# A change to a kernel

A Trainium2 kernel in raw Bass. Each change is traced through the code before it is run; then its result is given, and at the end why.

## The inputs

From the reference program:

~~~python
kernel_name = 'mk_adj_preln_d4_adj_r2_6800c9'
~~~

The reference program's inputs, by name, type and shape:

~~~text
x: float32 [64, 128, 128]
adj: float32 [64, 128, 128]
nodemask: float32 [64, 128]
L0_gnn_weight: float32 [5, 128, 128]
L0_gnn_w_ih: float32 [384, 128]
L0_gnn_w_hh: float32 [384, 128]
L0_gnn_b_ih: float32 [384]
L0_gnn_b_hh: float32 [384]
L1_gnn_theta: float32 [128, 128]
L1_gnn_W_h: float32 [128, 128]
L1_gnn_W_t: float32 [128, 128]
L1_gnn_b_t: float32 [128]
L2_gnn_W1: float32 [5, 128, 256]
L2_gnn_b1: float32 [5, 256]
L2_gnn_W2: float32 [5, 256, 128]
L2_gnn_b2: float32 [5, 128]
L2_gnn_fusion_w: float32 [5]
L3_gnn_W: float32 [128, 128]
L3_gnn_b: float32 [128]
~~~

## The kernel

This version passes the check below. Parts that the changes do not touch are left out, as marked.

~~~python
import concourse.bass as bass
from concourse import mybir
from contextlib import ExitStack
LN_EPS = 1e-5
QUAD = 4
QUADS = 4
LAYERS = 5
GROUP_RUNS = [[(0, 25)], [(0, 9)], [(0, 1), (9, 15)], [(6, 9), (12, 15)], [(3, 6), (9, 12)]]
GROUP_GRAPHS = [4, 8, 16, 16, 16]
ZONE = 25
def graph_stack(nc, x, adj, nodemask, conv_w, w_ih, w_hh, b_ih, b_hh, theta, W_h, W_t, b_t,
                W1, b1, W2, b2, fusion_w, W3, b3, out):
    f32, f32r = mybir.dt.float32, mybir.dt.float32r
    ALU, ACT, AX = mybir.AluOpType, mybir.ActivationFunctionType, mybir.AxisListType
    B, N, D = x.shape
    RG = QUAD * QUADS
    HALF = RG // 2
    ROUNDS = B // RG
    STEPS = LAYERS * QUADS
    PRODUCED = STEPS + QUADS
    E = W1.shape[2]
    EH = E // 128
    NG = len(GROUP_RUNS)
    SIZE = [sum(b - a for a, b in runs) for runs in GROUP_RUNS]
    TILES = [(g, t * G, G, G * SIZE[g]) for g, G in enumerate(GROUP_GRAPHS) for t in range(RG // G)]
    TILES.sort(key=lambda tile: tile[1] + tile[2])
    NT = len(TILES)
    ctx = ExitStack()
    with ctx:
        ctx.enter_context(nc.allow_non_contiguous_dma("small transposed loads at the start"))
        def sb(name, shape, dt=f32):
            return ctx.enter_context(nc.sbuf_tensor(name, shape, dt))
        ident = sb("ident", [128, 128])
        neg_half, neg_one, eps_ln, eps_deg = (sb(n, [128, RG]) for n in ("neg_half", "neg_one", "eps_ln", "eps_deg"))
        top_ones = sb("top_ones", [128, 128])
        gmask = [sb(f"gmask{g}", [128, GROUP_GRAPHS[g]]) for g in range(NG)]
        mask_nat = sb("mask_nat", [B, 128])
        w3T = sb("w3T", [128, 128])
        mask_all = sb("mask_all", [128, B])
        whh_hi, whh_lo = sb("whh_hi", [128, 3, 128], f32r), sb("whh_lo", [128, 3, 128], f32r)
        wc_hi, wc_lo = sb("wc_hi", [128, LAYERS, 384], f32r), sb("wc_lo", [128, LAYERS, 384], f32r)
        bih, bhh, brz = sb("bih", [128, 3]), sb("bhh", [128, 3]), sb("brz", [128, 2])
        brz2 = sb("brz2", [128, 2])
        wl1 = sb("wl1", [128, 384])
        bt_bc, b3_bc = sb("bt_bc", [128, 128]), sb("b3_bc", [128, 128])
        w1_sb, w2_sb = sb("w1_sb", [128, NG, E]), sb("w2_sb", [128, NG, EH, 128])
        b1_sb, b2_sb = sb("b1_sb", [128, NG, EH]), sb("b2_sb", [128, NG])
        fw, fmax, fexp, fsum, finv, fshare = (sb(n, [128, NG if n in ("fw", "fexp", "fshare") else 1])
                                              for n in ("fw", "fmax", "fexp", "fsum", "finv", "fshare"))
        x_in = sb("x_in", [128, RG, 128])
        adj_in = sb("adj_in", [128, RG, 128])
        x_res = sb("x_res", [128, RG, 128])
        edge = sb("edge", [128, RG, 128])
        adjT = sb("adjT", [128, RG, 128])
        adjTI = sb("adjTI", [128, RG, 128])
# ... lines 56 to 67 left out
        hT = sb("hT", [128, RG, 128])
# ... lines 69 to 82 left out
        blocks0, blocks = sb("blocks0", [128, NT, 128]), sb("blocks", [128, NT, 128])
        normT = sb("normT", [128, NT, 128])
        packed = sb("packed", [128, NT, 128])
        sup1 = sb("sup1", [128, 2, E])
        hid = sb("hid", [128, 2, EH, 128])
        sup2 = sb("sup2", [128, 2, 128])
        conv2 = sb("conv2", [128, 2, 128])
        fused = sb("fused", [128, ZONE, RG])
        y = [hT[:, q * QUAD:(q + 1) * QUAD, :] for q in range(QUADS)]
        scaled = [packed[:, 4 * i:4 * i + QUAD, :] for i in range(2)]
        bank = [ctx.enter_context(nc.psum_tensor(f"bank{i}", [128, 512], f32)) for i in range(2)]
        quad_bank = ctx.enter_context(nc.psum_tensor("quad_bank", [128, 4, 512], f32))
        bank += [quad_bank[:, i, :] for i in range(4)]
        bank += [ctx.enter_context(nc.psum_tensor(f"bank{i}", [128, 512], f32)) for i in (6, 7)]
        T_BANK, G_BANK, R_BANK, Z_BANK, H_BANK, I_BANK, A_BANK, B_BANK = bank
        sem = {n: ctx.enter_context(nc.semaphore(n)) for n in (
            "weights_loaded", "late_weights_loaded", "x_loaded", "adj_loaded", "rows_loaded", "stored",
            "x_res_loaded", "adj_in_free", "rows_free", "pe_passed", "dve_passed",
            "cleared", "consts", "dve_setup", "dve_turns", "w_turned", "w_turned_read", "wc_made", "wc_hi_made", "setup_done", "fexp_done",
            "mask_round", "degs", "degs_eps", "norm1_ready", "dis_ready", "norms", "adj_turned", "adjT_ready", "adjTI_made",
            "adjT_scaled", "adjTI_scaled", "edge_ready",
            "group_sum", "group_safe", "group_pow", "blocks_half", "blocks_ready",
            "blocks_turned", "normT_ready",
            "h_new", "h_hi_new", "h_lo_new", "h_turned", "hn_ready", "g_made", "g_hi_ready",
            "g_lo_ready", "gates_r", "gates_h", "hb_ready", "gates_n", "gates_z", "r_ready", "z_ready",
            "rh_ready", "pre_ready", "n_ready", "hd_ready", "zd_ready",
# ... lines 109 to 115 left out
        for L in range(4):
            for n in ("stats", "mv", "var", "pow", "rstd", "xn", "turned", "h"):
                sem[f"ln{L}_{n}"] = ctx.enter_context(nc.semaphore(f"ln{L}_{n}"))
        def cols(q):
            return slice(q * QUAD, (q + 1) * QUAD)
        def per_graph(t, q):
            return t[:, cols(q)].unsqueeze(2).to_broadcast([128, QUAD, 128])
        def per_quad(t):
            return t[:].unsqueeze(1).to_broadcast([128, QUAD, 128])
        def quad(t):
            return t.rearrange("p (b d) -> p b d", b=QUAD)
        def turns(stages, units=QUADS):
            def turn_of(turn):
                for n in reversed(range(len(stages))):
                    if 0 <= turn - n < units and stages[n]:
                        stages[n](turn - n)
            return [lambda turn=turn: turn_of(turn) for turn in range(units + len(stages) - 1)]
        def pipelined(stages, units=QUADS):
            for turn in turns(stages, units):
                turn()
        def middle_layers(second_layer, turn_zone, grouped):
            begun = {ENDS: (), ENDS + 1: (0,), ENDS + 2: (1,), ENDS + 3: range(2, len(grouped))}
            for t in range(3, ENDS + QUADS):
                second_layer[t]()
                if t >= ENDS:
                    if turn_zone:
                        turn_zone(t - ENDS)
                    for u in begun[t]:
                        grouped[u]()
        def both(first, second):
            def work():
                first()
                second()
            return work
        def pause(engine, passed):
            engine.sem_inc(sem[passed], 1)
        def snap(engine, value):
            return value if isinstance(value, int) else engine.snap(value)
        def every_round(engine, work):
            work(0, False, True)
            with engine.Fori(1, ROUNDS - 1) as r:
                work(r, True, True)
            work(ROUNDS - 1, True, False)
# ... lines 159 to 163 left out
        LAST_LAYER_STEPS = 15
        ENDS = 7
        N_EARLY, N_LATE = 8, 13
# ... lines 167 to 170 left out
        def _(sp):
            def load_adjacency(r):
                for b in range(0, RG, HALF):
                    sp.dma_start(adj_in[:, b:b + HALF], adj[bass.ds(r * RG + b, HALF)].rearrange("b n m -> n b m")
                                 ).then_inc(sem["adj_loaded"], 16)
            def load_rows(r):
                for g, t, ra, ca in row_loads:
                    G, runs = GROUP_GRAPHS[g], GROUP_RUNS[g]
                    n0 = sum(b - a for a, b in runs[:ra])
                    m0 = sum(b - a for a, b in runs[:ca])
                    (na, nb), (ma, mb) = runs[ra], runs[ca]
                    sp.dma_start(rows[g][n0 * G:(n0 + nb - na) * G, t, m0:m0 + mb - ma],
                                 adj[bass.ds(r * RG + t * G, G), na:nb, ma:mb].rearrange("b n m -> n b m")
                                 ).then_inc(sem["rows_loaded"], 16)
            def load_x(r):
                for b in range(0, RG, HALF):
                    sp.dma_start(x_in[:, b:b + HALF], x[bass.ds(r * RG + b, HALF)].rearrange("b n d -> n b d")
                                 ).then_inc(sem["x_loaded"], 16)
            load_x(0)
            w = sem["weights_loaded"]
# ... lines 191 to 200 left out
            w = sem["late_weights_loaded"]
# ... lines 202 to 210 left out
            def store_round(done):
                for q in range(QUADS):
                    sp.wait_ge(sem["out_ready"], done * QUADS + (q + 1 - QUADS))
                    sp.dma_start(out[bass.ds(done * RG + (q * QUAD - RG), QUAD)].rearrange("b n d -> n b d"),
                                 x_res[:, cols(q), :]).then_inc(sem["stored"], 16)
# ... lines 216 to 223 left out
                sp.wait_ge(sem["stored"], r * (16 * QUADS) + 16)
# ... lines 225 to 232 left out
            sp.wait_ge(sem["stored"], 16 + 16 * QUADS * ROUNDS)
        @block.tensor
        def _(pe):
            def turn_adjacency(r, q):
                dst = (A_BANK, B_BANK)[q % 2]
                pe.wait_ge(sem["adj_loaded"], r * 32 + 32)
                if q >= 2:
                    pe.wait_ge(sem["adjT_ready"], r * QUADS + q - 1)
                for j in range(QUAD):
                    last = nc.tensor.transpose(dst[:, j * 128:(j + 1) * 128], adj_in[:, q * QUAD + j, :], ident[:])
                last.then_inc(sem["adj_turned"], 1)
                if q == QUADS - 1:
                    pe.wait_ge(sem["adj_turned"], r * QUADS + QUADS)
                    pe.sem_inc(sem["adj_in_free"], 1)
            def turn_first_norm(r, q, after_adjacency=True):
                pe.wait_ge(sem["ln0_xn"], r * QUADS + q + 1)
                if q >= 2:
                    pe.wait_ge(sem["h_new"], r * PRODUCED + q - 1)
                elif after_adjacency:
                    pe.wait_ge(sem["adjT_ready"], r * QUADS + (QUADS - 1 + q))
                for j in range(QUAD):
                    last = nc.tensor.transpose((A_BANK, B_BANK)[q % 2][:, j * 128:(j + 1) * 128],
                                               xn0[:, q * QUAD + j, :], ident[:])
                last.then_inc(sem["ln0_turned"], 1)
            def turn_blocks(r, before):
                if before:
                    pe.wait_ge(sem["l3_scaled"], r * QUADS)
                pe.wait_ge(sem["adjT_ready"], r * QUADS + QUADS)
                pe.wait_ge(sem["blocks_ready"], r + 1)
                for k, (g, b0, G, n) in enumerate(TILES):
                    half, at = BLOCK_AT[k]
                    last = nc.tensor.transpose((A_BANK, B_BANK)[half][0:n, at:at + n], blocks[0:n, k, 0:n], ident[0:n, 0:n])
                last.then_inc(sem["blocks_turned"], 1)
            def turn_h(new, s):
                pe.wait_ge(sem["h_new"], new)
                for j in range(QUAD):
                    last = nc.tensor.transpose(T_BANK[:, j * 128:(j + 1) * 128], h[s][:, j * 128:(j + 1) * 128], ident[:])
                last.then_inc(sem["h_turned"], 1)
            def aggregate(step, s):
                pe.wait_ge(sem["hn_ready"], step + 1)
                for j in range(QUAD):
                    last = nc.tensor.matmul(G_BANK[:, j * 128:(j + 1) * 128], hn[s % 2][:, j, :],
                                            edge[:, s * QUAD + j, :], start=True, stop=True)
                last.then_inc(sem["g_made"], 1)
            def split_matmul(dst, w_hi, w_lo, m_hi, m_lo, start, stop):
                nc.tensor.matmul(dst[:], w_hi, m_hi, start=start, stop=False)
                nc.tensor.matmul(dst[:], w_lo, m_hi, start=False, stop=False)
                return nc.tensor.matmul(dst[:], w_hi, m_lo, start=False, stop=stop)
            def step_of(steps, new, n, following=True, middle=None):
# ... lines 282 to 296 left out
                ch, cl = wc_hi[:, layer, :], wc_lo[:, layer, :]
                split_matmul(R_BANK, ch[:, 0:128], cl[:, 0:128], g_hi[k][:], g_lo[k][:], False, True).then_inc(sem["gates_r"], 1)
                pe.wait_ge(sem["pre_ready"], steps + n + 1)
                split_matmul(I_BANK, ch[:, 256:384], cl[:, 256:384], g_hi[k][:], g_lo[k][:], True, True).then_inc(sem["gates_n"], 1)
                split_matmul(Z_BANK, ch[:, 128:256], cl[:, 128:256], g_hi[k][:], g_lo[k][:], False, True).then_inc(sem["gates_z"], 1)
            pe.wait_ge(sem["consts"], 1)
            pe.wait_ge(sem["weights_loaded"], 16 * N_EARLY)
            for i in range(3):
                nc.tensor.transpose(bank[2][:, i * 128:(i + 1) * 128], wih_nat[:, i, :], ident[:])
# ... lines 306 to 310 left out
            nc.tensor.transpose(bank[5][:, 128:256], w3_nat[:], ident[:])
            nc.tensor.transpose(bank[5][:, 256:256 + B], mask_nat[:], ident[0:B, 0:B]).then_inc(sem["w_turned"], 1)
            for q in range(QUADS):
                turn_first_norm(0, q, False)
# ... lines 315 to 321 left out
            def last_layer(done):
                middle, after = [None] * STEPS, [None] * STEPS
                def number(q):
                    return done * QUADS + (q + 1 - QUADS)
                def back(q):
                    if q == 0:
                        pe.wait_ge(sem["l2_added"], done * NT)
                    if q >= 2:
                        pe.wait_ge(sem["l2_out"], number(q - 2))
                    for j in range(QUAD):
                        last = nc.tensor.transpose((A_BANK, B_BANK)[q % 2][0:ZONE, j * 128:(j + 1) * 128], fused[:, :, q * QUAD + j], ident[:])
                    last.then_inc(sem["l2_back"], 1)
                def turn(q):
                    pe.wait_ge(sem["ln3_xn"], number(q))
                    if q:
                        pe.wait_ge(sem["ln3_h"], number(q - 1))
                    else:
                        pe.wait_ge(sem["l2_out"], number(QUADS - 1))
                    for j in range(QUAD):
                        last = nc.tensor.transpose(B_BANK[:, j * 128:(j + 1) * 128], xn[:, q * QUAD + j, :], ident[:])
                    last.then_inc(sem["ln3_turned"], 1)
                def linear(q):
                    pe.wait_ge(sem["ln3_h"], number(q))
                    if q:
                        pe.wait_ge(sem["l3_y"], number(q - 1))
                    for j in range(QUAD):
                        nc.tensor.matmul(A_BANK[:, j * 128:(j + 1) * 128], hT[:, q * QUAD + j, :], w3T[:],
                                         start=True, stop=False)
                        last = nc.tensor.matmul(A_BANK[:, j * 128:(j + 1) * 128], top_ones[:], b3_bc[:],
                                                start=False, stop=True)
                    last.then_inc(sem["l3_lin"], 1)
                def aggregate_last(q):
                    if q == 0:
                        pe.wait_ge(sem["adjTI_scaled"], number(QUADS - 1))
                        pe.wait_ge(sem["ln3_h"], number(QUADS - 1))
                    if q == 1:
                        pe.wait_ge(sem["l3_y"], number(QUADS - 1))
                    if q >= 2:
                        pe.wait_ge(sem["l3_scaled"], number(q - 2))
                    pe.wait_ge(sem["l3_y"], number(q))
                    for j in range(QUAD):
                        last = nc.tensor.matmul((B_BANK, A_BANK)[q % 2][:, j * 128:(j + 1) * 128], adjTI[:, q * QUAD + j, :], y[q][:, j, :],
                                                start=True, stop=True)
                    last.then_inc(sem["l3_agg"], 1)
# ... lines 366 to 372 left out
            def round_of_products(r, before, following):
                quads = snap(pe, r * QUADS)
                def turn_norm(L, q, dst):
                    pe.wait_ge(sem[f"ln{L}_xn"], quads + q + 1)
                    if q:
                        pe.wait_ge(sem[f"ln{L}_h"], quads + q)
                    for j in range(QUAD):
                        last = nc.tensor.transpose(dst[:, j * 128:(j + 1) * 128], xn[:, q * QUAD + j, :], ident[:])
                    last.then_inc(sem[f"ln{L}_turned"], 1)
                def turn_out(q):
                    pe.wait_ge(sem["h_new"], r * PRODUCED + STEPS + q + 1)
                    if q >= 2:
                        pe.wait_ge(sem["l1_x"], quads + q - 1)
                    elif q == 0:
                        pe.wait_ge(sem["normT_ready"], r + 1)
                    for j in range(QUAD):
                        last = nc.tensor.transpose((A_BANK, B_BANK)[q % 2][:, j * 128:(j + 1) * 128],
                                                   h[q][:, j * 128:(j + 1) * 128], ident[:])
                    last.then_inc(sem["l1_turned"], 1)
                def l1_linear(q):
                    if q == 0:
                        pe.wait_ge(sem["late_weights_loaded"], 16 * N_LATE)
                    pe.wait_ge(sem["ln1_h"], quads + q + 1)
                    if q == 0:
                        pe.wait_ge(sem["r_ready"], r * STEPS + STEPS + 1)
                    else:
                        pe.wait_ge(sem["l1_f_hom"], quads + q)
                    for j in range(QUAD):
                        last = nc.tensor.matmul(R_BANK[:, j * 128:(j + 1) * 128], hT[:, q * QUAD + j, :], wl1[:, 0:128],
                                                start=True, stop=True)
                    last.then_inc(sem["l1_hom_lin"], 1)
                    if q == 0:
                        pe.wait_ge(sem["z_ready"], r * STEPS + STEPS + 1)
                    else:
                        pe.wait_ge(sem["l1_gate"], quads + q)
                    for j in range(QUAD):
                        nc.tensor.matmul(Z_BANK[:, j * 128:(j + 1) * 128], hT[:, q * QUAD + j, :], wl1[:, 256:384],
                                         start=True, stop=False)
                        last = nc.tensor.matmul(Z_BANK[:, j * 128:(j + 1) * 128], top_ones[:], bt_bc[:],
                                                start=False, stop=True)
                    last.then_inc(sem["l1_gate_lin"], 1)
                    if q < 2:
                        pe.wait_ge(sem["hb_ready" if q == 0 else "pre_ready"], r * STEPS + STEPS + 1)
                    else:
                        pe.wait_ge(sem["l1_mix"], quads + q - 1)
                    for j in range(QUAD):
                        last = nc.tensor.matmul((H_BANK, I_BANK)[q % 2][:, j * 128:(j + 1) * 128], hT[:, q * QUAD + j, :],
                                                wl1[:, 128:256], start=True, stop=True)
                    last.then_inc(sem["l1_het_lin"], 1)
                def l1_aggregate(q):
                    if q == 0:
                        pe.wait_ge(sem["adjT_scaled"], quads + QUADS)
                    else:
                        pe.wait_ge(sem["l1_diff"], quads + q)
                    pe.wait_ge(sem["l1_f_hom"], quads + q + 1)
                    for j in range(QUAD):
                        last = nc.tensor.matmul(G_BANK[:, j * 128:(j + 1) * 128], adjT[:, q * QUAD + j, :],
                                                f_hom[:, q % 2, j * 128:(j + 1) * 128], start=True, stop=True)
                    last.then_inc(sem["l1_agg"], 1)
# ... lines 432 to 450 left out
                def turn_zone(q):
                    pe.wait_ge(sem["ln2_xn"], quads + q + 1)
                    pause(pe, "pe_passed")
                    for j in range(QUAD):
                        b = q * QUAD + j
                        last = nc.tensor.transpose(T_BANK[:, b * ZONE:(b + 1) * ZONE], xn[0:ZONE, b, :],
                                                   ident[0:ZONE, 0:ZONE])
                    last.then_inc(sem["zone_turned"], 1)
                tiles = snap(pe, r * NT)
                def l2_support(k):
                    g, b0, G, n = TILES[k]
                    pe.wait_ge(sem["packed_ready"], tiles + k + 1)
                    nc.tensor.matmul(R_BANK[0:n, 0:E], packed[:, k, 0:n], w1_sb[:, g, :],
                                     start=True, stop=True).then_inc(sem["l2_sup1"], 1)
                def l2_hidden(k):
                    g, b0, G, n = TILES[k]
                    pe.wait_ge(sem["l2_sup1_read"], tiles + k + 1)
                    for e in range(EH):
                        last = nc.tensor.matmul(Z_BANK[:, e * 128:e * 128 + n], sup1[0:n, k % 2, e * 128:(e + 1) * 128],
                                                normT[0:n, k, 0:n], start=True, stop=True)
                    last.then_inc(sem["l2_hid"], 1)
                def l2_support2(k):
                    g, b0, G, n = TILES[k]
                    pe.wait_ge(sem["l2_hid_read"], tiles + k + 1)
                    for e in range(EH):
                        last = nc.tensor.matmul(H_BANK[0:n, 0:128], hid[:, k % 2, e, 0:n], w2_sb[:, g, e, :],
                                                start=(e == 0), stop=(e == EH - 1))
                    last.then_inc(sem["l2_sup2"], 1)
                def l2_conv2(k):
                    g, b0, G, n = TILES[k]
                    pe.wait_ge(sem["l2_sup2_read"], tiles + k + 1)
                    if k:
                        pe.wait_ge(sem["l2_conv2_read"], tiles + k)
                    nc.tensor.matmul(I_BANK[:, 0:n], sup2[0:n, k % 2, :], normT[0:n, k, 0:n],
                                     start=True, stop=True).then_inc(sem["l2_conv2"], 1)
# ... lines 486 to 490 left out
                    def begin_aggregate():
                        pe.wait_ge(sem["edge_ready"], quads + (QUADS + 1))
                        aggregate(r * STEPS + STEPS, 0)
# ... lines 494 to 503 left out
        def _(act):
            def norm_relu(L, r, q, src, dst, parts=128, graphs=range(QUAD)):
                i = 0 if L == 0 else 1
                if graphs[0] == 0:
                    act.wait_ge(sem[f"ln{L}_rstd"], r * QUADS + q + 1)
                for j in graphs:
                    b = q * QUAD + j
                    last = nc.scalar.activation(dst[0:parts, j, :], src[0:parts, b, :], ACT.Relu,
                                                bias=shift[i][0:parts, b:b + 1], scale=rstd[i][0:parts, b:b + 1])
                if graphs[-1] == QUAD - 1:
                    last.then_inc(sem[f"ln{L}_xn"], 1)
            def first_h(r, q):
                act.wait_ge(sem["ln0_turned"], r * QUADS + q + 1)
                nc.scalar.activation(h[q][:], (A_BANK, B_BANK)[q % 2][:], ACT.Copy).then_inc(sem["h_new"], 1)
            def read_adjacency(r, q):
                act.wait_ge(sem["adj_turned"], r * QUADS + q + 1)
                nc.scalar.activation(adjT[:, cols(q), :], quad((A_BANK, B_BANK)[q % 2][:, :]), ACT.Copy
                                     ).then_inc(sem["adjT_ready"], 1)
            def read_blocks(r, tiles):
                if tiles[0] == 0:
                    act.wait_ge(sem["blocks_turned"], r + 1)
                for k in tiles:
                    n, (half, at) = TILES[k][3], BLOCK_AT[k]
                    last = nc.scalar.activation(normT[0:n, k, 0:n], (A_BANK, B_BANK)[half][0:n, at:at + n],
                                                ACT.Copy, scale=dinv[0:n, k:k + 1])
                if tiles[-1] == NT - 1:
                    last.then_inc(sem["normT_ready"], 1)
            def turned_h(step, s):
                act.wait_ge(sem["h_turned"], step + 1)
                nc.scalar.activation(hn[s % 2][:], quad(T_BANK[:, :]), ACT.Copy).then_inc(sem["hn_ready"], 1)
            def aggregate_hi(step, s):
                act.wait_ge(sem["g_made"], step + 1)
                nc.scalar.activation(g_hi[s % 2][:], G_BANK[:], ACT.Copy).then_inc(sem["g_hi_ready"], 1)
# ... lines 537 to 565 left out
                def normalise(q, graphs):
                    norm_relu(3, done - 1, q, x_res, xn[:, cols(q), :], graphs=graphs)
                def read_norm(q):
                    act.wait_ge(sem["ln3_turned"], done * QUADS + (q + 1 - QUADS))
                    nc.scalar.activation(hT[:, cols(q), :], quad(B_BANK[:, :]), ACT.Copy).then_inc(sem["ln3_h"], 1)
                def read_linear(q):
                    act.wait_ge(sem["l3_lin"], done * QUADS + (q + 1 - QUADS))
                    nc.scalar.activation(y[q], quad(A_BANK[:, :]), ACT.Copy).then_inc(sem["l3_y"], 1)
# ... lines 574 to 580 left out
            def round_of_activations(r, before, following):
                quads = snap(act, r * QUADS)
                def turned_norm(L, q):
                    act.wait_ge(sem[f"ln{L}_turned"], quads + q + 1)
                    nc.scalar.activation(hT[:, cols(q), :], quad(T_BANK[:, :]), ACT.Copy).then_inc(sem[f"ln{L}_h"], 1)
                def l1_read_linear(q):
                    k = q % 2
                    act.wait_ge(sem["l1_hom_lin"], quads + q + 1)
                    if q >= 2:
                        act.wait_ge(sem["l1_mix"], quads + q - 1)
                    nc.scalar.activation(f_hom[:, k, :], R_BANK[:], ACT.Copy).then_inc(sem["l1_f_hom"], 1)
                    act.wait_ge(sem["l1_gate_lin"], quads + q + 1)
                    nc.scalar.activation(gate_th[k][:], Z_BANK[:], ACT.Tanh, scale=0.5).then_inc(sem["l1_gate"], 1)
                def l1_exp(q):
                    k = q % 2
                    act.wait_ge(sem["l1_mix"], quads + q + 1)
                    nc.scalar.activation(neg[k][:], mix[k][:], ACT.Relu, scale=-1.0).then_inc(sem["l1_neg"], 1)
                    act.wait_ge(sem["l1_neg"], quads + q + 1)
                    if q >= 2:
                        act.wait_ge(sem["l1_elu"], quads + q - 1)
                    nc.scalar.activation(ex[k][:], quad(neg[k][:, :]), ACT.Exp, scale=-1.0).then_inc(sem["l1_exp"], 1)
# ... lines 602 to 614 left out
                        def norm_graph(q=b // QUAD, j=b % QUAD):
                            norm_relu(0, r + 1, q, x_in, xn0[:, cols(q), :], graphs=[j])
# ... lines 617 to 639 left out
                def read_support(k):
                    n = TILES[k][3]
                    act.wait_ge(sem["l2_sup1"], tiles + k + 1)
                    nc.scalar.activation(sup1[0:n, k % 2, :], R_BANK[0:n, 0:E], ACT.Copy).then_inc(sem["l2_sup1_read"], 1)
                def read_hidden(k):
                    g, b0, G, n = TILES[k]
                    act.wait_ge(sem["l2_hid"], tiles + k + 1)
                    for e in range(EH):
                        last = nc.scalar.activation(hid[:, k % 2, e, 0:n], Z_BANK[:, e * 128:e * 128 + n], ACT.Relu,
                                                    bias=b1_sb[:, g, e:e + 1])
                    last.then_inc(sem["l2_hid_read"], 1)
                act.wait_ge(sem["late_weights_loaded"], 16 * N_LATE)
                grouped = turns([read_support, read_hidden, None, None], NT)
                if following:
# ... lines 654 to 662 left out
                for piece in early[k] + late[k]:
                    piece()
        @block.gpsimd
        def _(pool):
            nc.gpsimd.memset(neg_half[:], -0.5)
            nc.gpsimd.memset(neg_one[:], -1.0)
            nc.gpsimd.memset(eps_ln[:], LN_EPS)
            nc.gpsimd.memset(eps_deg[:], 1e-6)
            nc.gpsimd.memset(deg2[:], 1.0)
            nc.gpsimd.memset(top_ones[:], 1.0)
            nc.gpsimd.memset(ident[:], 0.0).then_inc(sem["cleared"], 1)
            pool.wait_ge(sem["cleared"], 1)
            nc.gpsimd.affine_select(out=top_ones[:], in_=top_ones[:], compare_op=ALU.is_equal, fill=0.0, base=0,
                                    pattern=[[0, 128]], channel_multiplier=1)
            nc.gpsimd.affine_select(out=ident[:], in_=ident[:], compare_op=ALU.not_equal, fill=1.0, base=0,
                                    pattern=[[-1, 128]], channel_multiplier=1).then_inc(sem["consts"], 1)
            pool.wait_ge(sem["consts"], 1)
            pool.sem_inc(sem["stored"], 16)
            for n in ("hb_ready", "r_ready", "z_ready", "pre_ready"):
                pool.sem_inc(sem[n], 1)
            def power(L, r, q):
                c, i = cols(q), 0 if L == 0 else 1
                pool.wait_ge(sem[f"ln{L}_mv"], r * QUADS + q + 1)
                nc.gpsimd.tensor_tensor(var_eps[i][:, c], mv[i][:, c, 1], eps_ln[:, c], ALU.add)
                nc.gpsimd.tensor_tensor(neg_mean[i][:, c], mv[i][:, c, 0], neg_one[:, c], ALU.mult).then_inc(sem[f"ln{L}_var"], 1)
                pool.wait_ge(sem[f"ln{L}_var"], r * QUADS + q + 1)
                nc.gpsimd.tensor_tensor(rstd[i][:, c], var_eps[i][:, c], neg_half[:, c], ALU.pow).then_inc(sem[f"ln{L}_pow"], 1)
                pool.wait_ge(sem[f"ln{L}_pow"], r * QUADS + q + 1)
                nc.gpsimd.tensor_tensor(shift[i][:, c], neg_mean[i][:, c], rstd[i][:, c], ALU.mult).then_inc(sem[f"ln{L}_rstd"], 1)
            def group_power(r):
                pool.wait_ge(sem["group_safe"], r + 1)
                nc.gpsimd.tensor_tensor(deg_pow[:], deg_safe[:], neg_half[:, 0:NT], ALU.pow).then_inc(sem["group_pow"], 1)
            def low_half(new, s):
                pool.wait_ge(sem["h_hi_new"], new + 1)
                nc.gpsimd.tensor_tensor(h_lo[s][:], h[s][:], h_hi[s][:].bitcast(f32), ALU.subtract).then_inc(sem["h_lo_new"], 1)
            for q in range(QUADS):
                power(0, 0, q)
            for q in range(QUADS):
                low_half(q, q)
            def round_of_small_work(r, before, following):
                quads = snap(pool, r * QUADS)
                def mask_of_round():
                    nc.gpsimd.tensor_copy(mask_r[:], mask_all[:, bass.ds(r * RG, RG)]).then_inc(sem["mask_round"], 1)
                def add_identity(q):
                    pool.wait_ge(sem["adjT_ready"], quads + q + 1)
                    nc.gpsimd.tensor_tensor(adjTI[:, cols(q), :], adjT[:, cols(q), :],
                                            per_quad(ident), ALU.add).then_inc(sem["adjTI_made"], 1)
                def second_layer_degrees():
                    pool.wait_ge(sem["degs"], r * QUADS + QUADS)
                    nc.gpsimd.tensor_tensor(degs1[:], deg1[:], eps_deg[:], ALU.add)
                    nc.gpsimd.tensor_scalar(degs3[:], deg3[:], 1.0, 1e-8, ALU.add, ALU.add).then_inc(sem["degs_eps"], 1)
                    pool.wait_ge(sem["degs_eps"], r + 1)
                    nc.gpsimd.tensor_tensor(norm1[:], degs1[:], neg_half[:], ALU.pow).then_inc(sem["norm1_ready"], 1)
                def last_layer_degrees():
                    nc.gpsimd.tensor_tensor(dis[:], degs3[:], neg_half[:], ALU.pow).then_inc(sem["dis_ready"], 1)
                    pool.wait_ge(sem["dis_ready"], r + 1)
                    nc.gpsimd.tensor_tensor(dis_mask[:], dis[:], mask_r[:], ALU.mult).then_inc(sem["norms"], 1)
                def scale_adjT(q):
                    pool.wait_ge(sem["norm1_ready"], r + 1)
                    nc.gpsimd.tensor_tensor(adjT[:, cols(q), :], adjT[:, cols(q), :], per_graph(norm1, q),
                                            ALU.mult).then_inc(sem["adjT_scaled"], 1)
                def scale_adjTI(q):
                    pool.wait_ge(sem["adjTI_made"], quads + q + 1)
                    nc.gpsimd.tensor_tensor(adjTI[:, cols(q), :], adjTI[:, cols(q), :], per_graph(dis, q),
                                            ALU.mult).then_inc(sem["adjTI_scaled"], 1)
                def clear_fused():
                    nc.gpsimd.memset(fused[:], 0.0).then_inc(sem["fused_zero"], 1)
                second_layer = turns([lambda q: power(1, r, q), None, None, None, None, None,
                                      lambda q: power(2, r, q)])
# ... lines 732 to 764 left out
        def _(dve):
            def graph_stats(L, q, src, parts=128):
                i = 0 if L == 0 else 1
                for j in range(QUAD):
                    last = nc.vector.bn_stats(stats[i][0:parts, q * QUAD + j, :], src[0:parts, q * QUAD + j, :])
                last.then_inc(sem[f"ln{L}_stats"], 1)
            def mean_variance(L, r, q, parts=128):
                i = 0 if L == 0 else 1
                dve.wait_ge(sem[f"ln{L}_stats"], r * QUADS + q + 1)
                pause(dve, "dve_passed")
                for j in range(QUAD):
                    last = nc.vector.bn_aggr(mv[i][0:parts, q * QUAD + j, :], stats[i][0:parts, q * QUAD + j, :])
                last.then_inc(sem[f"ln{L}_mv"], 1)
            def norm_stats(L, r, q, src, parts=128):
                graph_stats(L, q, src, parts)
                mean_variance(L, r, q, parts)
            def edges(r, q):
                if q == 0:
                    dve.wait_ge(sem["adj_loaded"], r * 32 + 32)
                nc.vector.tensor_scalar(edge[:, cols(q), :], adj_in[:, cols(q), :], 0.0, None,
                                        ALU.not_equal).then_inc(sem["edge_ready"], 1)
            def degrees_abs(q):
                nc.vector.tensor_reduce(out=deg1[:, cols(q)], in_=adj_in[:, cols(q), :], op=ALU.add, axis=AX.X,
                                        apply_absolute_value=True)
            def degrees(r, q):
                nc.vector.tensor_reduce(out=deg3[:, cols(q)], in_=adj_in[:, cols(q), :], op=ALU.add, axis=AX.X
                                        ).then_inc(sem["degs"], 1)
                if q == QUADS - 1:
                    dve.wait_ge(sem["degs"], r * QUADS + QUADS)
                    dve.sem_inc(sem["adj_in_free"], 1)
            def group_degrees(r):
                dve.wait_ge(sem["rows_loaded"], (r + 1) * (16 * len(row_loads)))
                for k, (g, b0, G, n) in enumerate(TILES):
                    last = nc.vector.reduce_sum(deg2[0:n, k:k + 1], rows[g][0:n, b0 // G, :], axis=AX.X)
                last.then_inc(sem["group_sum"], 1)
                dve.wait_ge(sem["group_sum"], 3 * r + 1)
                nc.vector.tensor_scalar(deg_zero[:], deg2[:], -1.0, None, ALU.is_equal)
                nc.vector.tensor_scalar(deg_some[:], deg2[:], -1.0, None, ALU.not_equal).then_inc(sem["group_sum"], 1)
                dve.wait_ge(sem["group_sum"], 3 * r + 2)
                nc.vector.scalar_tensor_tensor(deg_safe[:], deg2[:], 1.0, deg_zero[:], ALU.add, ALU.add).then_inc(sem["group_safe"], 1)
            def group_norms(r):
                dve.wait_ge(sem["group_pow"], r + 1)
                nc.vector.tensor_tensor(dinv[:], deg_pow[:], deg_some[:], ALU.mult).then_inc(sem["group_sum"], 1)
                dve.wait_ge(sem["group_sum"], 3 * r + 3)
            def group_blocks(r, half):
                for k, (g, b0, G, n) in list(enumerate(TILES))[(NT // 2) * half:NT // 2 if half == 0 else NT]:
                    m = SIZE[g]
                    last = nc.vector.scalar_tensor_tensor(
                        blocks0[0:n, k, 0:n].rearrange("p (m b) -> p m b", b=G),
                        rows[g][0:n, b0 // G, :].unsqueeze(2).to_broadcast([n, m, G]), dinv[0:n, k:k + 1],
                        gmask[g][0:n, :].unsqueeze(1).to_broadcast([n, m, G]), ALU.mult, ALU.mult)
                last.then_inc(sem["blocks_half"], 1)
            def group_identity(r, half):
                dve.wait_ge(sem["blocks_half"], 2 * r + 1 + half)
                if half:
                    dve.sem_inc(sem["rows_free"], 1)
                for k, (g, b0, G, n) in list(enumerate(TILES))[(NT // 2) * half:NT // 2 if half == 0 else NT]:
                    last = nc.vector.scalar_tensor_tensor(blocks[0:n, k, 0:n], ident[0:n, 0:n], dinv[0:n, k:k + 1],
                                                          blocks0[0:n, k, 0:n], ALU.mult, ALU.add)
                if half:
                    last.then_inc(sem["blocks_ready"], 1)
            def split_h(new, s):
                dve.wait_ge(sem["h_new"], new + 1)
                nc.vector.tensor_copy(h_hi[s][:], h[s][:]).then_inc(sem["h_hi_new"], 1)
            def aggregate_lo(step, s):
                dve.wait_ge(sem["g_hi_ready"], step + 1)
                nc.vector.tensor_tensor(g_lo[s % 2][:], G_BANK[:], g_hi[s % 2][:].bitcast(f32),
                                        ALU.subtract).then_inc(sem["g_lo_ready"], 1)
            def step_of(steps, new, n, following=True, beside=()):
                s, k = n % QUADS, n % 2
                if following:
# ... lines 836 to 846 left out
                dve.wait_ge(sem["n_ready"], steps + n + 1)
                nc.vector.tensor_tensor(hd[k][:], h[s][:], gn[k][:], ALU.subtract).then_inc(sem["hd_ready"], 1)
                dve.wait_ge(sem["hd_ready"], steps + n + 1)
                dve.wait_ge(sem["z_ready"], steps + n + 2)
                nc.vector.scalar_tensor_tensor(zd[k][:], gz[k][:], 1.0, hd[k][:], ALU.add, ALU.mult).then_inc(sem["zd_ready"], 1)
                dve.wait_ge(sem["zd_ready"], steps + n + 1)
                nc.vector.scalar_tensor_tensor(h[s][:], zd[k][:], 0.5, gn[k][:], ALU.mult, ALU.add).then_inc(sem["h_new"], 1)
                if n < STEPS - QUADS:
                    split_h(new + QUADS + n, s)
            dve.wait_ge(sem["x_loaded"], 32)
            for q in range(QUADS):
                norm_stats(0, 0, q, x_in)
            dve.wait_ge(sem["weights_loaded"], 16 * N_EARLY)
            dve.wait_ge(sem["consts"], 1)
            nc.vector.tensor_tensor(brz2[:], bih[:, 0:2], bhh[:, 0:2], ALU.add).then_inc(sem["dve_turns"], 1)
            for g, G in enumerate(GROUP_GRAPHS):
                n = G * SIZE[g]
# ... lines 864 to 875 left out
            nc.vector.tensor_tensor(whh_lo[:], bank[3][:, 0:384].rearrange("e (g c) -> e g c", g=3),
                                    whh_hi[:].bitcast(f32), ALU.subtract).then_inc(sem["w_turned_read"], 1)
            nc.vector.tensor_reduce(out=fmax[:], in_=fw[:], op=ALU.max, axis=AX.X, negate=True).then_inc(sem["dve_setup"], 1)
            for q in range(QUADS):
                split_h(q, q)
# ... lines 881 to 895 left out
                def grouped_residual(q):
                    dve.wait_ge(sem["l2_back"], done * QUADS + (q + 1 - QUADS))
                    nc.vector.tensor_tensor(x_res[0:ZONE, cols(q), :], quad((A_BANK, B_BANK)[q % 2][:, :])[0:ZONE],
                                            x_res[0:ZONE, cols(q), :], ALU.add).then_inc(sem["l2_out"], 1)
                def stats_of(q):
                    dve.wait_ge(sem["l2_out"], done * QUADS + (q + 1 - QUADS))
                    graph_stats(3, q, x_res)
                def scale(q):
                    dve.wait_ge(sem["l3_agg"], done * QUADS + (q + 1 - QUADS))
                    if q == 0:
                        dve.wait_ge(sem["norms"], done)
                    nc.vector.tensor_tensor(scaled[q % 2], quad((B_BANK, A_BANK)[q % 2][:, :]), per_graph(dis_mask, q),
                                            ALU.mult).then_inc(sem["l3_scaled"], 1)
                def finish(q):
                    dve.wait_ge(sem["l3_scaled"], done * QUADS + (q + 1 - QUADS))
                    nc.vector.scalar_tensor_tensor(x_res[:, cols(q), :], scaled[q % 2], 0.0, x_res[:, cols(q), :],
                                                   ALU.max, ALU.add).then_inc(sem["out_ready"], 1)
# ... lines 913 to 919 left out
            def round_of_elementwise(r, before, following):
                quads = snap(dve, r * QUADS)
                def next_stats(q):
                    if q == 0:
                        dve.wait_ge(sem["x_loaded"], r * 32 + 64)
                    graph_stats(0, q, x_in)
                def l1_residual(q):
# ... lines 927 to 938 left out
                def l1_gate(q):
# ... lines 940 to 948 left out
                    dve.wait_ge(sem["l1_het_lin"], quads + q + 1)
                    nc.vector.tensor_tensor(diff[k][:], agg_n[k][:], het[:], ALU.subtract).then_inc(sem["l1_diff"], 1)
                    dve.wait_ge(sem["l1_diff"], quads + q + 1)
                    nc.vector.scalar_tensor_tensor(gated[k][:], gate_th[k][:], 1.0, diff[k][:], ALU.add, ALU.mult
# ... lines 953 to 958 left out
                def l1_finish(q):
                    k = q % 2
                    dve.wait_ge(sem["l1_exp"], quads + q + 1)
                    nc.vector.scalar_tensor_tensor(gated[k][:], mix[k][:], 0.0, ex[k][:, :, :].rearrange("p b d -> p (b d)"),
                                                   ALU.max, ALU.add).then_inc(sem["l1_elu"], 1)
                    dve.wait_ge(sem["l1_elu"], quads + q + 1)
                    nc.vector.scalar_tensor_tensor(x_res[:, cols(q), :], quad(gated[k][:, :]), -1.0, x_res[:, cols(q), :],
                                                   ALU.add, ALU.add).then_inc(sem["l1_out"], 1)
                    dve.wait_ge(sem["l1_out"], quads + q + 1)
                    norm_stats(2, r, q, x_res, ZONE)
                second_layer = turns([l1_residual, None, None, None, l1_gate, None, l1_finish, None])
                gap, after = last_layer(r) if before else ([()] * STEPS, [()] * STEPS)
                for q in range(QUADS):
                    if not before:
                        gap[q], after[q] = (lambda q=q: degrees_abs(q),), (lambda q=q: degrees(r, q),)
                    if following:
                        gap[5 + q] += (lambda q=q: next_stats(q),)
                        after[5 + q] += (lambda q=q: mean_variance(0, r + 1, q),)
                after[6] += (lambda: group_degrees(r),)
                after[8] += (lambda: group_norms(r),)
                for half in range(2):
                    gap[9 + half] += (lambda half=half: group_blocks(r, half),)
                    after[9 + half] += (lambda half=half: group_identity(r, half),)
                for k in range(3):
                    after[17 + k] += (second_layer[k],)
                aggregate_lo(r * STEPS, 0)
                for k in range(STEPS):
                    step_of(r * STEPS, r * PRODUCED, k, k + 1 < STEPS, gap[k])
# ... lines 987 to 989 left out
                def read_support2(k):
                    n = TILES[k][3]
                    dve.wait_ge(sem["l2_sup2"], tiles + k + 1)
                    nc.vector.tensor_copy(sup2[0:n, k % 2, :], H_BANK[0:n, 0:128]).then_inc(sem["l2_sup2_read"], 1)
                def add_group(k):
                    g, b0, G, n = TILES[k]
                    dve.wait_ge(sem["l2_conv2"], tiles + k + 1)
                    nc.vector.tensor_scalar(conv2[:, k % 2, 0:n], I_BANK[:, 0:n], b2_sb[:, g:g + 1], 0.0,
                                            ALU.add, ALU.max).then_inc(sem["l2_conv2_read"], 1)
                    dve.wait_ge(sem["l2_conv2_read"], tiles + k + 1)
                    if k:
# ... lines 1001 to 1010 left out
                    last.then_inc(sem["l2_added"], 1)
                dve.wait_ge(sem["late_weights_loaded"], 16 * N_LATE)
                grouped = turns([None, None, read_support2, add_group], NT)
                if following:
# ... lines 1015 to 1025 left out
_INS = ['x', 'adj', 'nodemask', 'L0_gnn_weight', 'L0_gnn_w_ih', 'L0_gnn_w_hh', 'L0_gnn_b_ih', 'L0_gnn_b_hh',
        'L1_gnn_theta', 'L1_gnn_W_h', 'L1_gnn_W_t', 'L1_gnn_b_t', 'L2_gnn_W1', 'L2_gnn_b1', 'L2_gnn_W2',
        'L2_gnn_b2', 'L2_gnn_fusion_w', 'L3_gnn_W', 'L3_gnn_b']
def kernel(**inputs):
# ... lines 1030 to 1034 left out
    for name in _INS:
        a = np.ascontiguousarray(inputs[name])
        arrays[f"in_{name}"] = a
        args.append(nc.dram_tensor(f"in_{name}", a.shape, mybir.dt.from_np(a.dtype), kind="ExternalInput").ap())
    shape = tuple(inputs["x"].shape)
    args.append(nc.dram_tensor("out_x", shape, mybir.dt.float32, kind="ExternalOutput").ap())
# ... lines 1041 to 1044 left out
~~~

## The check

Each version is built for the chip and then run in the instruction-level simulator with its race detector on. The run must end, and the outputs must be finite and agree with the reference within bounds. A version can fail by a data race, a semaphore race, a deadlock, NaN or inf, wrong values, a read of memory that it has not written, or a refusal by the build. The simulator fills memory that was never written with NaN and refuses most reads of bytes that still belong to an earlier tile.

## Change 1, to the kernel above

~~~diff
--- before.py
+++ after.py
@@ -32,7 +32,6 @@
             return ctx.enter_context(nc.sbuf_tensor(name, shape, dt))
         ident = sb("ident", [128, 128])
         neg_half, neg_one, eps_ln, eps_deg = (sb(n, [128, RG]) for n in ("neg_half", "neg_one", "eps_ln", "eps_deg"))
-        top_ones = sb("top_ones", [128, 128])
         gmask = [sb(f"gmask{g}", [128, GROUP_GRAPHS[g]]) for g in range(NG)]
         mask_nat = sb("mask_nat", [B, 128])
         w3T = sb("w3T", [128, 128])
@@ -43,6 +42,8 @@
         brz2 = sb("brz2", [128, 2])
         wl1 = sb("wl1", [128, 384])
         bt_bc, b3_bc = sb("bt_bc", [128, 128]), sb("b3_bc", [128, 128])
+        bias_rows = sb("bias_rows", [128, 2, 128], f32r)
+        ones_r = sb("ones_r", [128, 128], f32r)
         w1_sb, w2_sb = sb("w1_sb", [128, NG, E]), sb("w2_sb", [128, NG, EH, 128])
         b1_sb, b2_sb = sb("b1_sb", [128, NG, EH]), sb("b2_sb", [128, NG])
         fw, fmax, fexp, fsum, finv, fshare = (sb(n, [128, NG if n in ("fw", "fexp", "fshare") else 1])
@@ -89,6 +90,7 @@
         conv2 = sb("conv2", [128, 2, 128])
         fused = sb("fused", [128, ZONE, RG])
         y = [hT[:, q * QUAD:(q + 1) * QUAD, :] for q in range(QUADS)]
+        bias_hi, bias_low = packed[:, 0:2, :], packed[:, 2:4, :]
         scaled = [packed[:, 4 * i:4 * i + QUAD, :] for i in range(2)]
         bank = [ctx.enter_context(nc.psum_tensor(f"bank{i}", [128, 512], f32)) for i in range(2)]
         quad_bank = ctx.enter_context(nc.psum_tensor("quad_bank", [128, 4, 512], f32))
@@ -96,7 +98,7 @@
         bank += [ctx.enter_context(nc.psum_tensor(f"bank{i}", [128, 512], f32)) for i in (6, 7)]
         T_BANK, G_BANK, R_BANK, Z_BANK, H_BANK, I_BANK, A_BANK, B_BANK = bank
         sem = {n: ctx.enter_context(nc.semaphore(n)) for n in (
-            "weights_loaded", "late_weights_loaded", "x_loaded", "adj_loaded", "rows_loaded", "stored",
+            "weights_loaded", "late_weights_loaded", "bias_rows_made", "x_loaded", "adj_loaded", "rows_loaded", "stored",
             "x_res_loaded", "adj_in_free", "rows_free", "pe_passed", "dve_passed",
             "cleared", "consts", "dve_setup", "dve_turns", "w_turned", "w_turned_read", "wc_made", "wc_hi_made", "setup_done", "fexp_done",
             "mask_round", "degs", "degs_eps", "norm1_ready", "dis_ready", "norms", "adj_turned", "adjT_ready", "adjTI_made",
@@ -122,6 +124,8 @@
             return t[:, cols(q)].unsqueeze(2).to_broadcast([128, QUAD, 128])
         def per_quad(t):
             return t[:].unsqueeze(1).to_broadcast([128, QUAD, 128])
+        def bias_row(i):
+            return bias_rows[:, i, :].unsqueeze(1).to_broadcast([128, QUAD, 128])
         def quad(t):
             return t.rearrange("p (b d) -> p b d", b=QUAD)
         def turns(stages, units=QUADS):
@@ -344,11 +348,10 @@
                     pe.wait_ge(sem["ln3_h"], number(q))
                     if q:
                         pe.wait_ge(sem["l3_y"], number(q - 1))
-                    for j in range(QUAD):
-                        nc.tensor.matmul(A_BANK[:, j * 128:(j + 1) * 128], hT[:, q * QUAD + j, :], w3T[:],
-                                         start=True, stop=False)
-                        last = nc.tensor.matmul(A_BANK[:, j * 128:(j + 1) * 128], top_ones[:], b3_bc[:],
-                                                start=False, stop=True)
+                    nc.tensor.matmul(A_BANK[:], ones_r[:], bias_row(1), start=True, stop=False)
+                    for j in range(QUAD):
+                        last = nc.tensor.matmul(A_BANK[:, j * 128:(j + 1) * 128], hT[:, q * QUAD + j, :], w3T[:],
+                                                start=False, stop=j == QUAD - 1)
                     last.then_inc(sem["l3_lin"], 1)
                 def aggregate_last(q):
                     if q == 0:
@@ -392,6 +395,7 @@
                 def l1_linear(q):
                     if q == 0:
                         pe.wait_ge(sem["late_weights_loaded"], 16 * N_LATE)
+                        pe.wait_ge(sem["bias_rows_made"], 4)
                     pe.wait_ge(sem["ln1_h"], quads + q + 1)
                     if q == 0:
                         pe.wait_ge(sem["r_ready"], r * STEPS + STEPS + 1)
@@ -405,11 +409,10 @@
                         pe.wait_ge(sem["z_ready"], r * STEPS + STEPS + 1)
                     else:
                         pe.wait_ge(sem["l1_gate"], quads + q)
-                    for j in range(QUAD):
-                        nc.tensor.matmul(Z_BANK[:, j * 128:(j + 1) * 128], hT[:, q * QUAD + j, :], wl1[:, 256:384],
-                                         start=True, stop=False)
-                        last = nc.tensor.matmul(Z_BANK[:, j * 128:(j + 1) * 128], top_ones[:], bt_bc[:],
-                                                start=False, stop=True)
+                    nc.tensor.matmul(Z_BANK[:], ones_r[:], bias_row(0), start=True, stop=False)
+                    for j in range(QUAD):
+                        last = nc.tensor.matmul(Z_BANK[:, j * 128:(j + 1) * 128], hT[:, q * QUAD + j, :], wl1[:, 256:384],
+                                                start=False, stop=j == QUAD - 1)
                     last.then_inc(sem["l1_gate_lin"], 1)
                     if q < 2:
                         pe.wait_ge(sem["hb_ready" if q == 0 else "pre_ready"], r * STEPS + STEPS + 1)
@@ -669,11 +672,8 @@
             nc.gpsimd.memset(eps_ln[:], LN_EPS)
             nc.gpsimd.memset(eps_deg[:], 1e-6)
             nc.gpsimd.memset(deg2[:], 1.0)
-            nc.gpsimd.memset(top_ones[:], 1.0)
             nc.gpsimd.memset(ident[:], 0.0).then_inc(sem["cleared"], 1)
             pool.wait_ge(sem["cleared"], 1)
-            nc.gpsimd.affine_select(out=top_ones[:], in_=top_ones[:], compare_op=ALU.is_equal, fill=0.0, base=0,
-                                    pattern=[[0, 128]], channel_multiplier=1)
             nc.gpsimd.affine_select(out=ident[:], in_=ident[:], compare_op=ALU.not_equal, fill=1.0, base=0,
                                     pattern=[[-1, 128]], channel_multiplier=1).then_inc(sem["consts"], 1)
             pool.wait_ge(sem["consts"], 1)
@@ -823,6 +823,22 @@
                                                           blocks0[0:n, k, 0:n], ALU.mult, ALU.add)
                 if half:
                     last.then_inc(sem["blocks_ready"], 1)
+            def make_bias_rows():
+                dve.wait_ge(sem["late_weights_loaded"], 16 * N_LATE)
+                nc.vector.tensor_scalar(ones_r[:], ident[:], 0.0, 1.0, ALU.mult, ALU.add)
+                nc.vector.tensor_copy(bias_hi[:, 0].bitcast(f32r), bt_bc[:])
+                nc.vector.tensor_copy(bias_hi[:, 1].bitcast(f32r), b3_bc[:]).then_inc(sem["bias_rows_made"], 1)
+                dve.wait_ge(sem["bias_rows_made"], 1)
+                for i, b in enumerate((bt_bc, b3_bc)):
+                    last = nc.vector.tensor_tensor(bias_low[:, i], b[:], bias_hi[:, i], ALU.subtract)
+                last.then_inc(sem["bias_rows_made"], 1)
+                dve.wait_ge(sem["bias_rows_made"], 2)
+                nc.vector.tensor_scalar(bias_low, bias_low, ident[:, 1:2], None, ALU.mult).then_inc(sem["bias_rows_made"], 1)
+                dve.wait_ge(sem["bias_rows_made"], 3)
+                for i in range(2):
+                    last = nc.vector.scalar_tensor_tensor(
+                        bias_rows[:, i], bias_hi[:, i], ident[:, 0:1], bias_low[:, i], ALU.mult, ALU.add)
+                last.then_inc(sem["bias_rows_made"], 1)
             def split_h(new, s):
                 dve.wait_ge(sem["h_new"], new + 1)
                 nc.vector.tensor_copy(h_hi[s][:], h[s][:]).then_inc(sem["h_hi_new"], 1)
@@ -974,6 +990,8 @@
                     if following:
                         gap[5 + q] += (lambda q=q: next_stats(q),)
                         after[5 + q] += (lambda q=q: mean_variance(0, r + 1, q),)
+                if not before:
+                    after[12] += (make_bias_rows,)
                 after[6] += (lambda: group_degrees(r),)
                 after[8] += (lambda: group_norms(r),)
                 for half in range(2):
~~~

### Trace

1. The hunks, in order.
 - `top_ones` [128,128] f32 is removed.
 - `bias_rows` [128,2,128] f32r and `ones_r` [128,128] f32r are added in SBUF.
 - `bias_hi` and `bias_low` become views of `packed[:, 0:2, :]` and `packed[:, 2:4, :]`.
 - One semaphore, `bias_rows_made`, is added.
 - `bias_row(i)` is a view [128,4,128] that repeats one row of `bias_rows` four times.
 - `linear` in `last_layer` writes A_BANK with one 512-column bias matmul, then four accumulating matmuls.
 - `l1_linear` gains `pe.wait_ge(sem["bias_rows_made"], 4)` at q == 0, and Z_BANK gets the same rewrite.
 - Pool loses the memset and the `affine_select` of `top_ones`.
 - VectorE gains `make_bias_rows`, placed in `after[12]` when `before` is false.

2. Value of the old bias term. `top_ones` kept 1.0 where `channel_multiplier*p == 0`, so only its row 0 was one. The product gave b[0, n] for every output row. In the new version `ones_r` is 1 everywhere, so the product is the sum over partitions of `bias_rows[p, i, n]`. Which rows are nonzero? `ident[:, 0:1]` is 1 only at partition 0, and `ident[:, 1:2]` only at partition 1. Row 0 is hi·1 + low·0, row 1 is hi·0 + low·1, and the rest are 0. The sum is hi + low, which is b if rows 0 and 1 of `b` hold the same bias. The loads of `bt_bc` and `b3_bc` are in omitted lines. The old matmul multiplied all 128 rows by 0 or 1, so they had to be finite. No visible memset fills them, and the `_bc` names indicate a broadcast load. Nothing printed contradicts equal rows.

3. Rounding. `bias_hi[:, 0].bitcast(f32r)` is written by a copy from f32, and the remainder is taken by reading the same bytes as f32. On row 0, low has been multiplied by 0, so hi is stored again unchanged. On row 1 the low part is rounded once to f32r. The error is that of a second-order remainder. The kernel already splits `h_hi`/`h_lo` and `whh_hi`/`whh_lo` the same way.

4. VectorE dependencies inside `make_bias_rows`. Could a read come before its write? The second copy carries the increment to 1, and `wait_ge(..., 1)` precedes the subtractions. The first copy precedes it on VectorE's strict FIFO. The increment to 2 sits on the second subtraction and is awaited before the in-place scale. The scale's increment to 3 is awaited before the two final operations, and the second of those raises it to 4. The values 1, 2, 3, 4 each have one producer, all on one engine. `ones_r` has no increment of its own, but it precedes all four in that queue, so PE's wait for 4 covers it. The in-place scale has exactly matching input and output patterns.

5. Does the function run once? `if not before` holds only for `work(0, False, True)`, outside the Fori, so the total is 4 for the whole program. PE's wait for 4 recurs in each round and is simply already met after round 0. The line that runs `after[k]` is left out. `after[6]` and `after[8]` carry essential work, so that list is executed.

6. Could the added wait deadlock? At step 12 VectorE waits for `late_weights_loaded` at 16·13 = 208. SP's late-load section stands before `store_round` and before the per-round transfers. Its lines are left out, but no printed line there depends on a VectorE step after 12. PE reaches `l1_linear` q = 0 after `ln1_xn`, which depends on VectorE's `l1_residual` at `after[17]` or later, and 17 comes after 12. So the new PE wait lies behind work that already requires step 12 to be over.

7. The alias on `packed`. `packed` is [128,9,128], since the tile counts are 4+2+1+1+1 = 9, so blocks 0 to 3 exist. Who else touches them around step 12 of round 0? `scaled[0]` is `packed[:, 0:4]`, used only in `last_layer`, which is skipped when `before` is false. `pack_zone` is left out, but it feeds `packed_ready` after the second-layer norm. That norm needs `l1_out` and `norm_stats(2, ...)` from VectorE, issued and signalled long after `make_bias_rows`. PE's `zone_turned` also lies behind `bias_rows_made` at 4. Thus the scratch reads end before `packed` is filled. Later rounds never read the scratch again, because `bias_rows` has its own bytes.

8. Writers before readers. `ident` is complete by `consts`, which VectorE waits for in its setup. `bt_bc` and `b3_bc` are covered by the late count, and by the early count if they belong there. `packed` blocks 0–1 are fully written before being read, and blocks 2–3 are written by both subtractions. `bias_rows[:, 0]` and `[:, 1]` are both written. No NaN from unwritten memory enters.

9. PSUM in `l1_linear`. For q = 0 the `z_ready` wait, and for q ≥ 1 the `l1_gate` wait, stands before the first Z_BANK write. The bias matmul now touches all 512 columns at once, where the old code began with 128. Both waits mean ScalarE's whole-bank read has finished, so the wider first write is covered. `start=True` clears the bank's written-bits and then sets them over 512 columns. Each following matmul with `start=False` adds to its 128 columns. As the Trainium skill's page on PSUM states, a matmul without the first flag accumulates where the bit is set. All four `j` therefore give bias + hT·W. Only j = 3 has `stop=True`; the same page says that flag has no observable effect on hardware, and the last matmul closes the bank-wide group.

10. PSUM in `linear`. For q = 0, `ln3_h` follows `turn(0)`, which waited for `l2_out` of q = 3, so VectorE's reads of A_BANK from `back(0)` and `back(2)` are done. For q = 1, 2 and 3, `l3_y` of the previous q covers ScalarE's read. The bank is free each time. PE has already passed `bias_rows_made` ≥ 4 in the first round's `l1_linear`, since `last_layer` runs only for done ≥ 1.

11. Operand legality. Stationary `ones_r` and moving `bias_row(i)` are both f32r, and both were written as f32r, as the split matmuls' operands are. The moving count is 4·128 = 512, at the limit, and the output is 2 KiB, one bank. The step-0 dimension lies in the free axis, with partitions alone on dim 0. The destination is [128,512] while the moving view is [128,4,128]; element counts agree, and no line or Trainium skill text requires equal ranks. The following f32 matmuls add into the same fp32 bank; mixing operand dtypes between instructions leaves the accumulator unchanged. VectorE operands all start at partition 0, so no quadrant mismatch arises.

12. Space and leftovers. Growth is 1024 + 512 − 512 = 1024 bytes per partition; the total cannot be formed because declarations are left out. The removed Pool instructions carried no increment. `cleared` and `consts` remain on the `ident` instructions. No printed use of `top_ones` survives.

13. Weighing. No certain fault appears. The riskiest new access is the scratch in `packed`, closed by `if not before` with `after[12]`, and by the second-layer chain through `l1_out`. The remaining doubts are the rank difference of the 512-column moving view, the unseen SBUF total and the unseen bias loads. The forecast is that the version passes.

Verdict before the run: it passes the check (chance of passing: 80 in 100).

### Result

The version passed the check. It also gave the right result on a Trainium2 chip.

## Why change 1 passed

A near version failed with a data race:

~~~text
RaceCondition: Single-core race (core 0)
READ(packed) without proper synchronization with prior op WRITE(packed) which is DVE instruction #232, but this READ is only synchronized with DVE instructions through #231.
Prior Instruction I-6405 : DVE TensorScalarPtr wait:S[bias_rows_made]>=2 out=[dt.float32@packed_set+256:[[1152, 128], [1, 128]]] in=[dt.float32@packed_set+256:[[1152, 128], [1, 128]], dt.float32@ident_set+1:[[128, 128], [1, 1]]] op0=AluOpType.mult reverse0=False op1=AluOpType.bypass reverse1=False apply_transpose=False is_tensor_scalar_addr=False is_scalar_tensor_tensor=False is_tensor_tensor_scan=False negate_second_output=False 
[cut]
~~~

From that version to this one:

~~~diff
--- before.py
+++ after.py
@@ -396,5 +396,5 @@
                     if q == 0:
                         pe.wait_ge(sem["late_weights_loaded"], 16 * N_LATE)
-                        pe.wait_ge(sem["bias_rows_made"], 3)
+                        pe.wait_ge(sem["bias_rows_made"], 4)
                     pe.wait_ge(sem["ln1_h"], quads + q + 1)
                     if q == 0:
@@ -834,7 +834,7 @@
                 last.then_inc(sem["bias_rows_made"], 1)
                 dve.wait_ge(sem["bias_rows_made"], 2)
+                nc.vector.tensor_scalar(bias_low, bias_low, ident[:, 1:2], None, ALU.mult).then_inc(sem["bias_rows_made"], 1)
+                dve.wait_ge(sem["bias_rows_made"], 3)
                 for i in range(2):
-                    nc.vector.tensor_scalar(bias_low[:, i], bias_low[:, i], ident[:, 1:2], None, ALU.mult)
-                    pause(dve, "dve_passed")
                     last = nc.vector.scalar_tensor_tensor(
                         bias_rows[:, i], bias_hi[:, i], ident[:, 0:1], bias_low[:, i], ALU.mult, ALU.add)
~~~

The weakest place is the scratch in `packed`: VectorE scales `bias_low`, then reads it at once on the same engine. In this version the scale carries `.then_inc(sem["bias_rows_made"], 1)`, and `dve.wait_ge(sem["bias_rows_made"], 3)` holds the two `scalar_tensor_tensor` operations until it has completed.

The near version put a `tensor_scalar` on `bias_low[:, i]` in the loop, followed by `pause(dve, "dve_passed")`. That helper only does `engine.sem_inc`: it waits for nothing and is not attached to the producing instruction. The message names the unprotected write as I-6405, waiting for `bias_rows_made` >= 2, with output at `packed_set+256`, which is block 2, `bias_low[:, 0]`. So it is the first trip's scale. The cut text hides the reader; it is likely the `scalar_tensor_tensor` directly after it, synchronized "only" through #231 while the write is #232.

The deciding rule is from the Trainium skill's VectorE page: a same-engine read after write is not made safe by the drain; a semaphore is among the things that make it safe. The race detector reports the unsynchronized read accordingly.

The alias itself raised no race in the passing run: `if not before` excludes `scaled` in that round. The lines that fill `packed` for the grouped layer are left out; by the printed chain they should come after `l1_out`, behind `after[12]`.

The trace in hindsight. The forecast was right, and step 4 decided it: each dependent VectorE read follows a wait on the producer's increment, at 1, 2 and 3. Step 2 guessed that rows 0 and 1 of the bias loads are equal. Steps 5, 6, 8 and 9 rested partly on left-out lines: the caller of `after[k]`, the late loads, the bias loads and the per-step producer of `z_ready`. Step 7 relied on unseen `pack_zone` being ordered. The pass settles the operand shape of the 512-column view, the space and the values for the checked inputs. The correct chip result supports the values there separately.

To carry over. When a scratch value is computed and consumed by consecutive VectorE instructions, check that the producer, or a later VectorE operation before the consumer, carries an increment and that the consumer waits for it, or that an explicit drain stands between them; a bare `sem_inc` between them orders nothing.
